# A change to a kernel

A Trainium2 kernel in raw Bass. Each change is traced through the code before it is run; then its result is given, and at the end why.

## The inputs

From the reference program:

~~~python
kernel_name = 'mk_gnn_resnorm_d4_gnn_r32_60a571'
~~~

The reference program's inputs, by name, type and shape:

~~~text
x: float32 [3125, 256]
src: int32 [53125]
dst: int32 [53125]
edge_weight: float32 [53125]
L0_gnn_W: float32 [256, 256]
L0_gnn_b: float32 [256]
L1_gnn_W_rel: float32 [256, 256]
L1_gnn_b_rel: float32 [256]
L1_gnn_W_root: float32 [256, 256]
L2_gnn_W: float32 [4, 256, 64]
L2_gnn_att: float32 [4, 128]
L3_gnn_W: float32 [256, 256]
L3_gnn_b: float32 [256]
~~~

## The kernel

This version passes the check below. Parts that the changes do not touch are left out, as marked.

~~~python
from contextlib import ExitStack
import numpy as np
import concourse.bass as bass
from concourse import mybir
ALU = mybir.AluOpType
ACT = mybir.ActivationFunctionType
AX_X = mybir.AxisListType.X
F32 = mybir.dt.float32
BF16 = mybir.dt.bfloat16
I32 = mybir.dt.int32
P = 128
WIN = 48
KC = 5
SLOTS = 5
BIG = 1e30
EPS = 1e-5
SLOPE = 0.01
NEG = -1000.0
LO, HI = 64, 50
def gnn_program(nc, x, src, dst, edge_weight, w0, b0, w_rel, b_rel, w_root, w_att, att, w3, b3, out):
    N, D = x.shape
    E = src.shape[0]
    H, _, F = w_att.shape
    EP = max(p for p in range(1, P + 1) if E % (p * KC * SLOTS) == 0)
    GROUPS = E // (EP * KC)
    TURNS = GROUPS // SLOTS
    NT = -(-N // P)
    TT = NT // SLOTS
    NPAD = NT * P
    LAST = N - (NT - 1) * P
    assert NT % SLOTS == 0 and NPAD - N >= WIN and LO * HI == NPAD and D == 2 * P
    FH = F + 1
    ZG = H * FH + 2 * H
    ES, ED = H * FH, H * FH + H
    HW = H * WIN
    SWEEPS = -(-N // WIN)
    ctx = ExitStack()
    with ctx:
        def sb(name, shape, dt=F32):
            return ctx.enter_context(nc.sbuf_tensor(name, shape, dt))
        def sem(name):
            return ctx.enter_context(nc.semaphore(name))
        tables = [nc.dram_tensor(f"table{L}", (NPAD, ZG if L == 2 else D), F32, kind="Internal").ap()
# ... lines 44 to 46 left out
        iota_w = sb("iota_w", [P, WIN])
        iota_lo = sb("iota_lo", [P, LO])
        iota_hi = sb("iota_hi", [P, HI])
        ident = sb("ident", [P, P])
        ones = sb("ones", [P, P])
# ... lines 52 to 83 left out
        ring = sb("ring", [P, SLOTS * KC * ZG])
        rows = ring[:, :].rearrange("p (s c z) -> p s c z", s=SLOTS, c=KC)
        at = 0
        def carve(k, w):
            nonlocal at
            v = ring[:, at:at + SLOTS * k * w].rearrange("p (s k w) -> p s k w", s=SLOTS, k=k)
            at += SLOTS * k * w
            return v
        xn = carve(1, D)
        stg = carve(H, P)
        xnT = carve(2, P)
        zt = carve(1, ZG)
        assert at <= SLOTS * KC * ZG
        idx = sb("idx", [EP, SLOTS, KC], I32)
        rel = sb("rel", [EP, SLOTS, KC])
        hot = sb("hot", [EP, SLOTS, KC, WIN])
        pen = sb("pen", [EP, 2, KC, WIN])
        val_all = sb("val", [P, 3 * KC * HW])
        val = val_all[0:EP, :].rearrange("p (a c w) -> p a c w", a=3, c=KC)
        prob = sb("prob", [EP, 2, KC, HW])
        vmax = sb("vmax", [EP, HW])
        hotT = sb("hotT", [WIN, KC, EP])
        edw = sb("edw", [WIN, SLOTS, H])
        lg = sb("lg", [EP, 4, KC, H])
        mg = sb("mg", [2 * WIN, 2])
        dg = sb("dg", [2 * WIN, 2, 2 * WIN])
        mnew = sb("mnew", [P, HW])
        dm = sb("dm", [P, HW])
        resc = sb("resc", [P, 2, HW])
        pre = val_all[:, 0:SLOTS * D].rearrange("p (s f) -> p s f", s=SLOTS)
        stats = sb("stats", [P, SLOTS, 6])
        mv = sb("mv", [P, SLOTS, 2])
        std = sb("std", [P, SLOTS, 1])
        rstd = sb("rstd", [P, SLOTS, 1])
        den = sb("den", [P, SLOTS, 3, H])
        oh_lo = prob[:, 0, :, :].rearrange("p c w -> p (c w)").bitcast(BF16)[:, 0:5 * KC * LO].rearrange(
            "p (s c l) -> p s c l", s=5, c=KC)
        oh_hi = prob[:, 1, :, :].rearrange("p c w -> p (c w)").bitcast(BF16)[:, 0:5 * KC * HI].rearrange(
            "p (s c l) -> p s c l", s=5, c=KC)
        att_b = rows[:, 3, 0:H, 0:2 * F]
        lo_f, hi_f, lo_i, dst_i = (big2[0:EP, 2 * NPAD + j * GROUPS * KC:2 * NPAD + (j + 1) * GROUPS * KC].rearrange(
            "p (g k) -> p g k", g=GROUPS) for j in range(4))
        lo_i, dst_i = lo_i.bitcast(I32), dst_i.bitcast(I32)
        banks = [ctx.enter_context(nc.psum_tensor(f"bank{i}", [P, 512], F32)) for i in range(8)]
        sum_banks = (banks[0], banks[1], banks[7])
        hotT_banks = (banks[2], banks[3])
        ed_bank, vmaxT_bank, mb_bank = banks[4], banks[5], banks[6]
        ld_edges = sem("ld_edges")
        ld_w = sem("ld_w")
        ld_x = sem("ld_x")
        s_const = sem("s_const")
        s_dve = sem("s_dve")
        s_x24 = sem("s_x24")
# ... lines 137 to 154 left out
        e_stg, e_y, e_u, e_v, e_st, e_mv, e_std, e_rstd, e_xn, e_T, e_Tc, e_z, e_zc, e_r, e_done = (
            sem(f"e_{n}") for n in ("stg", "y", "u", "v", "st", "mv", "std", "rstd", "xn", "T", "Tc", "z", "zc", "r", "done"))
        layers = []
        for L in range(4):
# ... lines 159 to 170 left out
        def tile_cols(t):
            return bass.ds(t * P, P)
        block = ctx.enter_context(nc.Block())
        @block.sync
        def _(sp):
# ... lines 176 to 180 left out
            for a, d in ((w0_sb, w0), (w3_sb, w3)):
                sp.dma_start(a[:], d.rearrange("(k p) o -> p k o", p=P)).then_inc(ld_w, 16)
            sp.dma_start(rows[:, 0, 0:2, 0:D], w_rel.rearrange("(k p) i -> p k i", p=P)).then_inc(ld_w, 16)
            sp.dma_start(rows[:, 1, 0:2, 0:D], w_root.rearrange("(k p) i -> p k i", p=P)).then_inc(ld_w, 16)
            for k in range(2):
                sp.dma_start(rows[:, 2, k, 0:D].rearrange("p (h f) -> p h f", h=H),
# ... lines 187 to 195 left out
            def write_table(L, done, source, width):
                e = 0 if L == 1 else L * NT
                tv = tables[L + 1].rearrange("(t p) f -> p t f", p=P)
                for q in range(TT):
                    sp.wait_ge(done, e + SLOTS * (q + 1))
                    sp.dma_start(tv[:, SLOTS * q:SLOTS * (q + 1), :],
                                 source[:, :, 0, 0:width]).then_inc(layers[L + 1]["table_written"], 16)
# ... lines 203 to 205 left out
            for L in range(4):
# ... lines 207 to 209 left out
                with sp.Fori(0, nsw) as r:
# ... lines 211 to 213 left out
                    with sp.Fori(0, TURNS) as q:
                        for s in range(SLOTS):
# ... lines 216 to 219 left out
                            if L == 2:
                                base = sp.value_load(base_i[0:1, bass.ds(q * SLOTS + s, 1)], min_val=0, max_val=NPAD - WIN)
                                sp.wait_ge(y["ed_ps"], i + 1)
                                sp.dma_start(edw[:, s, :], tables[2][bass.ds(base, WIN), ED:ED + H]).then_inc(edw_loaded[s], 16)
                if L < 3:
                    write_table(L, e_zc if L == 1 else e_xn, zt if L == 1 else xn, ZG if L == 1 else D)
# ... lines 226 to 234 left out
        def _(pool):
# ... lines 236 to 239 left out
            nc.gpsimd.iota(ident[:], [[1, P]], base=0, channel_multiplier=-1,
                           allow_small_or_imprecise_dtypes=True).then_inc(s_const, 1)
            pool.wait_ge(s_sweeps, 1)
            nsw = pool.value_load(nsw_i[0:1, 0:1], min_val=1, max_val=SWEEPS)
            for L in range(4):
# ... lines 245 to 249 left out
                elif L != 2:
                    pool.wait_ge(e_done, NT if L == 1 else 2 * NT)
                with pool.Fori(0, nsw) as r:
                    with pool.Fori(0, TURNS) as q:
# ... lines 254 to 262 left out
        def _(act):
            act.wait_ge(s_deg, 1)
            nc.scalar.activation(dinv[:], deg[:], ACT.Sqrt).then_inc(s_sqd, 1)
            for q in range(TT):
                for s in range(SLOTS):
                    t = q * SLOTS + s
                    act.wait_ge(s_xsT, t + 1)
                    nc.scalar.copy(xsT[:, :, t * P:(t + 1) * P],
                                   banks[t % 4][:, 0:2 * P].rearrange("p (k n) -> p k n", k=2)).then_inc(s_xsc, 1)
            act.wait_ge(s_sweeps, 1)
            nsw = act.value_load(nsw_i[0:1, 0:1], min_val=1, max_val=SWEEPS)
            def attention_turn(y, r, q):
                for step in range(SLOTS + 3):
                    if step < SLOTS:
                        s = step
                        i = r * GROUPS + q * SLOTS + s
                        act.wait_ge(y["hotT_ps"], i + 1)
                        act.wait_ge(y["ed_ps"], i + SLOTS)
                        nc.scalar.copy(hotT[:, 0:3, :], hotT_banks[0][0:WIN, 0:3 * EP].rearrange("p (c e) -> p c e", c=3))
                        nc.scalar.copy(hotT[:, 3:5, :],
                                       hotT_banks[1][0:WIN, 0:2 * EP].rearrange("p (c e) -> p c e", c=2)).then_inc(y["hotT_ready"], 1)
                    if step >= 3:
                        s = step - 3
                        i = r * GROUPS + q * SLOTS + s
                        act.wait_ge(y["dm_ready"], i + 1)
                        act.wait_ge(y["accmul"], i + 1)
                        nc.scalar.activation(resc[:, s % 2, :], dm[:, :], ACT.Exp).then_inc(y["resc_ready"], 1)
                        act.wait_ge(y["shifted"], i + 1)
                        act.wait_ge(y["slot_free"], i + SLOTS - 1)
                        nc.scalar.activation(prob[:, s % 2, :, :], val[:, s % 3, :, :], ACT.Exp).then_inc(y["prob_ready"], 1)
            for L in range(4):
                y = layers[L]
                if L == 2:
                    with act.Fori(0, nsw) as r:
                        with act.Fori(0, TURNS) as q:
                            attention_turn(y, r, q)
                def turn_of(q, first, e=L * NT):
                    for s in range(SLOTS):
# ... lines 301 to 303 left out
                        if not first:
                            act.wait_ge(e_y, e + t - SLOTS + 1)
                        if L == 2:
                            nc.scalar.copy(stg[0:FH, s, :, :], acc_h[0:FH, :, tile_cols(t)]).then_inc(e_stg, 1)
                        else:
                            nc.scalar.copy(stg[:, s, 0:2, :], acc[:, :, tile_cols(t)]).then_inc(e_stg, 1)
                    for s in range(SLOTS):
                        t = q * SLOTS + s
                        act.wait_ge(e_mv, e + t + 1)
                        nc.scalar.activation(std[:, s, :], mv[:, s, 1:2], ACT.Sqrt, bias=epsc[:, :]).then_inc(e_std, 1)
                    for s in range(SLOTS):
                        t = q * SLOTS + s
                        if L in (1, 2):
                            act.wait_ge(e_xn, e + t + 1)
                            ins = nc.scalar.copy(x_sb[:, bass.ds(t, 1), :].rearrange("p a f -> p (a f)"), xn[:, s, 0, :])
                            if L == 2:
                                ins.then_inc(e_done, 1)
                        if L in (0, 1):
                            act.wait_ge(e_T, e + t + 1)
                            if not first:
                                act.wait_ge(e_z, e + t - SLOTS + 1)
                            nc.scalar.copy(xnT[:, s, :, :], banks[s][:, 2 * P:4 * P].rearrange("p (k n) -> p k n", k=2)).then_inc(e_Tc, 1)
                    if L == 1:
                        for s in range(SLOTS):
                            t = q * SLOTS + s
                            act.wait_ge(e_z, e + t + 1)
                            if not first and s == 0:
                                act.wait_ge(layers[2]["table_written"], 16 * q)
                            zp = banks[5 + s % 3][:, 0:ZG]
                            nc.scalar.copy(zt[:, s, 0, 0:H * FH].rearrange("p (h f) -> p h f", h=H)[:, :, 0:F],
                                           zp[:, 0:H * FH].rearrange("p (h f) -> p h f", h=H)[:, :, 0:F])
                            nc.scalar.copy(zt[:, s, 0, ES:ZG], zp[:, ES:ZG]).then_inc(e_zc, 1)
                act.wait_ge(sums_done, L + 1)
                turn_of(0, True)
                with act.Fori(1, TT) as q:
                    turn_of(q, False)
        @block.vector
        def _(dve):
            n = [0]
            def link(ins):
                n[0] += 1
                ins.then_inc(s_dve, 1)
                dve.wait_ge(s_dve, n[0])
            V = nc.vector
# ... lines 348 to 360 left out
            V.tensor_reduce(gmin[:], dstf[:], AX_X, ALU.min)
            V.tensor_reduce(gmax[:], dstf[:], AX_X, ALU.max).then_inc(s_gm, 1)
            dve.wait_ge(s_gmT, 1)
            V.tensor_reduce(cmin[:], banks[4][0:GROUPS, 0:EP], AX_X, ALU.min)
            link(V.tensor_reduce(cmax[:], banks[4][0:GROUPS, EP:2 * EP], AX_X, ALU.max))
            link(V.tensor_tensor(cspan[:], cmax[:], cmin[:], ALU.subtract))
            V.tensor_scalar(dgmin[:, 0, :], ident[0:GROUPS, 0:GROUPS], cmin[:, 0:1], None, ALU.mult)
            V.tensor_scalar(dgmin[:, 1, :], ident[0:GROUPS, 0:GROUPS], cspan[:, 0:1], None, ALU.mult).then_inc(s_dg, 1)
            dve.wait_ge(s_bb, 1)
            V.tensor_copy(bmin[:], banks[5][:, 0:GROUPS])
# ... lines 371 to 394 left out
            for m, w in enumerate((wrelT, wrootT)):
                dve.wait_ge(s_wT, m + 1)
                V.tensor_copy(w[:].rearrange("p k o -> p (k o)"), banks[6 + m][:, :]).then_inc(s_wTc, 1)
            dve.wait_ge(s_cnt, GROUPS + SLOTS)
            cnt = banks[4][0:LO, 0:HI].rearrange("p (t b) -> p b t", b=2)
# ... lines 400 to 405 left out
            for t in range(NT):
                V.tensor_scalar(xs_sb[:, t, :], x_sb[:, t, :], dinv[:, t:t + 1], None, ALU.mult).then_inc(s_xs, 1)
            V.memset(rel[:, 0, :], 0.0).then_inc(ring_free, 1)
            dve.wait_ge(s_sweeps, 1)
            nsw = dve.value_load(nsw_i[0:1, 0:1], min_val=1, max_val=SWEEPS)
            def hots(y, L, i, g, s):
                dve.wait_ge(y["slot_free"], i + 1)
                V.tensor_scalar(rel[:, s, :], dstf[:, bass.ds(g, 1), :].rearrange("p a k -> p (a k)"),
                                base_f[0:EP, bass.ds(g, 1)], None, ALU.subtract).then_inc(y["relok"], 1)
                dve.wait_ge(y["relok"], i + 1)
                ins = V.tensor_tensor(hot[:, s], iota_w[0:EP, :].unsqueeze(1).to_broadcast([EP, KC, WIN]),
                                      rel[:, s, :].unsqueeze(2).to_broadcast([EP, KC, WIN]), ALU.is_equal)
                if L in (1, 3):
                    ins.then_inc(y["onehot"], 1)
                    dve.wait_ge(y["onehot"], i + 1)
                    ins = V.tensor_tensor(hot[:, s], hot[:, s],
                                          wgt[:, bass.ds(g, 1), :].rearrange("p a k -> p (a k)").unsqueeze(2).to_broadcast(
                                              [EP, KC, WIN]), ALU.mult)
                ins.then_inc(y["hot_ready"], 1)
            def attention_turn(y, r, q):
                bases = {}
                for step in range(SLOTS + 4):
                    if step < SLOTS:
                        s = step
                        i = r * GROUPS + q * SLOTS + s
                        hots(y, 2, i, q * SLOTS + s, s)
                        dve.wait_ge(y["hot_ready"], i + 1)
                        V.tensor_scalar(pen[:, s % 2], hot[:, s], 1.0, 3 * BIG, ALU.subtract, ALU.mult).then_inc(y["pen_ready"], 1)
                    if 1 <= step < SLOTS + 1:
                        s = step - 1
                        i = r * GROUPS + q * SLOTS + s
                        dve.wait_ge(y["gathered"][s], 16 * KC * (r * TURNS + q + 1))
                        dve.wait_ge(y["ed_ps"], i + SLOTS + 1)
                        V.tensor_tensor(lg[:, 0], rows[0:EP, s, :, ES:ES + H],
                                        ed_bank[0:EP, 0:KC * H].rearrange("p (c h) -> p c h", c=KC), ALU.add).then_inc(y["lg"], 1)
                        dve.wait_ge(y["lg"], 4 * i + 2)
                        V.scalar_tensor_tensor(out=lg[:, 1], in0=lg[:, 0], scalar=SLOPE, in1=lg[:, 0], op0=ALU.mult,
                                               op1=ALU.max).then_inc(y["lg"], 1)
                        dve.wait_ge(y["lg"], 4 * i + 3)
                        V.tensor_scalar(lg[:, 2], lg[:, 1], 0.0, NEG, ALU.is_equal, ALU.mult).then_inc(y["lg"], 1)
                        dve.wait_ge(y["lg"], 4 * i + 4)
                        V.tensor_tensor(lg[:, 3], lg[:, 1], lg[:, 2], ALU.add).then_inc(y["lg"], 1)
                        dve.wait_ge(y["lg"], 4 * i + 5)
                        dve.wait_ge(y["pen_ready"], i + 1)
                        dve.wait_ge(y["prob_ready"], i + 1 if s >= 2 else i + 2)
                        V.tensor_tensor(val[:, s % 3].rearrange("p c (h w) -> p c h w", h=H),
                                        pen[:, s % 2].unsqueeze(2).to_broadcast([EP, KC, H, WIN]),
                                        lg[:, 3].unsqueeze(3).to_broadcast([EP, KC, H, WIN]), ALU.add).then_inc(y["val_ready"], 1)
                        dve.wait_ge(y["val_ready"], i + 1)
                        dve.wait_ge(y["vmaxT"], i + 1)
                        V.tensor_reduce(vmax[:], val[:, s % 3].rearrange("p c w -> p w c"), AX_X, ALU.max).then_inc(y["vmax_ready"], 1)
                    if 2 <= step < SLOTS + 2:
                        s = step - 2
                        i = r * GROUPS + q * SLOTS + s
                        dve.wait_ge(y["vmaxT"], i + 2)
                        V.tensor_reduce(mg[:], vmaxT_bank[0:2 * WIN, 0:2 * EP].rearrange("p (k e) -> p k e", k=2), AX_X,
                                        ALU.max).then_inc(y["mg_ready"], 1)
                        dve.wait_ge(y["mg_ready"], i + 2)
                        dve.wait_ge(y["mb"], i + 1)
                        V.tensor_tensor(dg[:], ident[0:2 * WIN, 0:2 * WIN].unsqueeze(1).to_broadcast([2 * WIN, 2, 2 * WIN]),
                                        mg[:].unsqueeze(2).to_broadcast([2 * WIN, 2, 2 * WIN]), ALU.mult).then_inc(y["dg_ready"], 1)
                    if 3 <= step < SLOTS + 3:
                        s = step - 3
                        i = r * GROUPS + q * SLOTS + s
                        bases[s] = dve.value_load(base_i[0:1, bass.ds(q * SLOTS + s, 1)], min_val=0, max_val=NPAD - WIN)
                        rwin = runmax[:, :, bass.ds(bases[s], WIN)]
                        new = mnew[:].rearrange("p (h w) -> p h w", h=H)
                        dve.wait_ge(y["mb"], i + 2)
                        dve.wait_ge(y["rm_ready"], i + 1)
                        V.tensor_tensor(new, rwin, mb_bank[:, 0:HW].rearrange("p (h w) -> p h w", h=H),
                                        ALU.max).then_inc(y["mnew_ready"], 1)
                        dve.wait_ge(y["mnew_ready"], i + 2)
                        dve.wait_ge(y["resc_ready"], i + 1)
                        V.tensor_tensor(dm[:].rearrange("p (h w) -> p h w", h=H), rwin, new, ALU.subtract).then_inc(y["dm_ready"], 1)
                        V.tensor_tensor(val[:, s % 3], val[:, s % 3], mnew[0:EP].unsqueeze(1).to_broadcast([EP, KC, HW]),
                                        ALU.subtract).then_inc(y["shifted"], 1)
                        dve.wait_ge(y["dm_ready"], i + 1)
                        V.tensor_scalar(rwin, new, -BIG, None, ALU.max).then_inc(y["rm_ready"], 1)
                    if step >= 4:
                        s = step - 4
                        i = r * GROUPS + q * SLOTS + s
                        awin = acc_h[0:FH, :, bass.ds(bases[s], WIN)]
                        dve.wait_ge(y["resc_ready"], i + 2)
                        dve.wait_ge(y["added"], i + SLOTS)
                        V.tensor_tensor(awin, awin, resc[0:FH, s % 2].rearrange("p (h w) -> p h w", h=H), ALU.mult).then_inc(y["accmul"], 1)
                        dve.wait_ge(y["accmul"], i + 3)
                        dve.wait_ge(y["slot_free"], i + SLOTS + 1)
                        V.tensor_tensor(awin, awin, sum_banks[s % 3][0:FH, 0:HW].rearrange("p (h w) -> p h w", h=H),
                                        ALU.add).then_inc(y["added"], 1)
            for L in range(4):
                y = layers[L]
                link(V.tensor_copy(base_f[:], bmin[:]))
                dve.wait_ge(y["table_written"], 16 * TT)
                if L == 2:
                    V.memset(big1[:, :], 0.0)
                    link(V.memset(big2[:, :], -BIG))
                else:
                    link(V.memset(acc, 0.0))
                with dve.Fori(0, nsw) as r:
                    V.tensor_scalar(base_i[:], base_f[:], float(NPAD - WIN), None, ALU.min).then_inc(y["based"], 1)
                    dve.wait_ge(y["based"], r + 1)
                    dve.sem_inc(held, 1)
                    with dve.Fori(0, TURNS) as q:
                        if L != 2:
                            for s in range(SLOTS):
                                g = q * SLOTS + s
                                i = r * GROUPS + g
                                hots(y, L, i, g, s)
                                base = dve.value_load(base_i[0:1, bass.ds(g, 1)], min_val=0, max_val=NPAD - WIN)
                                dve.wait_ge(y["slot_free"], i + SLOTS + 1)
                                dve.wait_ge(y["added"], i + SLOTS)
                                win = acc[:, :, bass.ds(base, WIN)]
                                V.tensor_tensor(win, win, banks[s][:, 0:2 * WIN].rearrange("p (k n) -> p k n", k=2),
                                                ALU.add).then_inc(y["added"], 1)
                        else:
                            attention_turn(y, r, q)
                    V.tensor_scalar(base_f[:], base_f[:], float(WIN), None, ALU.add).then_inc(y["moved"], 1)
                    dve.wait_ge(y["moved"], r + 1)
                def turn_of(q, first, e=L * NT):
                    def tile_of(a, t):
                        return a[:, bass.ds(t, 1), :].rearrange("p a f -> p (a f)")
                    if L == 0:
                        for s in range(SLOTS):
# ... lines 529 to 531 left out
                            V.tensor_tensor(stg[:, s, 0:2, :], acc[:, :, tile_cols(t)], xsT[:, :, tile_cols(t)],
                                            ALU.add).then_inc(e_stg, 1)
                    for s in range(SLOTS):
                        t = q * SLOTS + s
# ... lines 536 to 541 left out
                        if L == 0:
                            V.scalar_tensor_tensor(out=u, in0=yp, scalar=dinv[:, bass.ds(t, 1)], in1=bias[:, 0, :],
                                                   op0=ALU.mult, op1=ALU.add).then_inc(e_v, 1)
                            dve.wait_ge(e_v, t + 1)
                            ins = V.scalar_tensor_tensor(out=u, in0=u, scalar=0.0, in1=xt, op0=ALU.max, op1=ALU.add)
                        elif L == 1:
                            ins = V.tensor_tensor(u, yp, xt, ALU.add)
                        elif L == 2:
# ... lines 550 to 553 left out
                            dve.wait_ge(e_v, NT + 5 * t + 2)
                            V.tensor_tensor(den[:, s, 1, :], den[:, s, 0, :], den[:, s, 2, :], ALU.add).then_inc(e_v, 1)
                            dve.wait_ge(e_v, NT + 5 * t + 3)
                            V.reciprocal(den[:, s, 0, :], den[:, s, 1, :]).then_inc(e_v, 1)
                            dve.wait_ge(e_v, NT + 5 * t + 4)
                            V.tensor_tensor(u.rearrange("p (h f) -> p h f", h=H), hp[:, :, 0:F],
                                            den[:, s, 0, :].unsqueeze(2).to_broadcast([P, H, F]), ALU.mult).then_inc(e_v, 1)
                            dve.wait_ge(e_v, NT + 5 * t + 5)
                            ins = V.tensor_tensor(u, u, xt, ALU.add)
                        else:
                            V.tensor_tensor(u, yp, bias[:, 2, :], ALU.add).then_inc(e_v, 1)
                            dve.wait_ge(e_v, 6 * NT + t + 1)
                            ins = V.scalar_tensor_tensor(out=u, in0=u, scalar=0.0, in1=xt, op0=ALU.max, op1=ALU.add)
# ... lines 567 to 580 left out
                    for s in range(SLOTS):
                        t = q * SLOTS + s
                        dve.wait_ge(e_rstd, e + t + 1)
                        if not first:
                            if s == 0:
                                dve.wait_ge(out_written if L == 3 else layers[L + 1]["table_written"] if L != 1 else e_zc,
                                            t if L == 1 else 16 * q)
                            if L == 0:
# ... lines 589 to 591 left out
                        V.tensor_scalar(xn[:, s, 0, :], pre[:, s, :], mv[:, s, 0:1], rstd[:, s, :], ALU.subtract,
                                        ALU.mult).then_inc(e_xn, 1)
                    if L == 0:
                        for s in range(SLOTS):
                            t = q * SLOTS + s
                            dve.wait_ge(e_z, e + t + 1)
                            V.tensor_tensor(pre[:, s, :], banks[5 + s % 3][:, 0:D], bias[:, 1, :], ALU.add).then_inc(e_r, 1)
                        for s in range(SLOTS):
                            t = q * SLOTS + s
                            dve.wait_ge(e_r, t + 1)
                            V.tensor_tensor(tile_of(x_sb, t), pre[:, s, :], xn[:, s, 0, :], ALU.add).then_inc(e_done, 1)
                dve.wait_ge(y["added"], nsw * GROUPS + SLOTS)
                if L == 0:
                    dve.wait_ge(s_xsc, NT)
# ... lines 606 to 612 left out
        def _(pe):
            mm = nc.tensor.matmul
            T = nc.tensor.transpose
            pe.wait_ge(s_gm, 1)
            T(banks[4][0:GROUPS, 0:EP], gmin[:], ident[0:EP, 0:EP])
            T(banks[4][0:GROUPS, EP:2 * EP], gmax[:], ident[0:EP, 0:EP]).then_inc(s_gmT, 1)
            pe.wait_ge(s_dg, 1)
            mm(banks[5][:, 0:2 * GROUPS], ones[0:GROUPS, :], dgmin[:].rearrange("p a g -> p (a g)"),
               start=True, stop=True).then_inc(s_bb, 1)
            pe.wait_ge(s_sweeps, 1)
            mm(banks[4][0:LO, 0:LO], zeros[:], zeros[:], start=True, stop=True)
# ... lines 624 to 638 left out
            for t in range(NT):
# ... lines 640 to 642 left out
                for k in range(2):
                    ins = T(banks[t % 4][:, k * P:(k + 1) * P], xs_sb[:, t, k * P:(k + 1) * P], ident[:, :])
                ins.then_inc(s_xsT, 1)
            pe.wait_ge(s_xsc, NT)
            def attention_products(y, r, q):
                for step in range(SLOTS + 3):
                    if step < SLOTS:
                        s = step
                        i = r * GROUPS + q * SLOTS + s
                        pe.wait_ge(y["hot_ready"], i + 1)
                        pe.wait_ge(y["hotT_ready"], i + 1)
                        pe.sem_inc(held, 1)
                        for c in range(KC):
                            b, at_ = (0, c) if c < 3 else (1, c - 3)
                            ins = T(hotT_banks[b][0:WIN, at_ * EP:(at_ + 1) * EP], hot[:, s, c, :], ident[0:EP, 0:EP])
                        ins.then_inc(y["hotT_ps"], 1)
                        pe.wait_ge(y["hotT_ready"], i + 2)
                        pe.wait_ge(edw_loaded[s], 16 * (r * TURNS + q + 1))
                        pe.wait_ge(y["lg"], 4 * i + 1)
                        for c in range(KC):
                            ins = mm(ed_bank[0:EP, c * H:(c + 1) * H], hotT[:, c, :], edw[:, s, :], start=True, stop=True)
                        ins.then_inc(y["ed_ps"], 1)
                    if 1 <= step < SLOTS + 1:
                        s = step - 1
                        i = r * GROUPS + q * SLOTS + s
                        pe.wait_ge(y["vmax_ready"], i + 1)
                        pe.wait_ge(y["mg_ready"], i + 1)
                        for k in range(2):
                            ins = T(vmaxT_bank[0:2 * WIN, k * EP:(k + 1) * EP], vmax[:, k * 2 * WIN:(k + 1) * 2 * WIN],
                                    ident[0:EP, 0:EP])
                        ins.then_inc(y["vmaxT"], 1)
                    if 2 <= step < SLOTS + 2:
                        s = step - 2
                        i = r * GROUPS + q * SLOTS + s
                        pe.wait_ge(y["dg_ready"], i + 1)
                        pe.wait_ge(y["mnew_ready"], i + 1)
                        mm(mb_bank[:, 0:HW], ones[0:2 * WIN, :], dg[:].rearrange("p k w -> p (k w)"),
                           start=True, stop=True).then_inc(y["mb"], 1)
                    if step >= 3:
                        s = step - 3
                        i = r * GROUPS + q * SLOTS + s
                        pe.wait_ge(y["prob_ready"], i + 4)
                        pe.wait_ge(y["added"], i + SLOTS - 1)
                        for h in range(H):
                            for c in range(KC):
                                ins = mm(sum_banks[s % 3][0:FH, h * WIN:(h + 1) * WIN], rows[0:EP, s, c, h * FH:(h + 1) * FH],
                                         prob[:, s % 2, c, h * WIN:(h + 1) * WIN], start=(c == 0), stop=(c == KC - 1))
                        ins.then_inc(y["slot_free"], 1)
            nsw = pe.value_load(nsw_i[0:1, 0:1], min_val=1, max_val=SWEEPS)
            for L in range(4):
                y = layers[L]
                if L:
                    pe.wait_ge(e_xn, L * NT)
                pe.sem_inc(y["slot_free"], SLOTS)
                pe.sem_inc(y["added"], SLOTS)
                if L == 2:
                    for credit, first in ((y["ed_ps"], SLOTS), (y["hotT_ready"], 1), (y["lg"], 1), (y["prob_ready"], 3), (y["vmaxT"], 1),
                                          (y["mg_ready"], 1), (y["mb"], 1), (y["mnew_ready"], 1), (y["rm_ready"], 1),
                                          (y["resc_ready"], 1), (y["accmul"], 2)):
                        pe.sem_inc(credit, first)
                with pe.Fori(0, nsw) as r:
                    with pe.Fori(0, TURNS) as q:
                        if L != 2:
                            for s in range(SLOTS):
                                i = r * GROUPS + q * SLOTS + s
                                pe.wait_ge(y["hot_ready"], i + 1)
                                pe.wait_ge(y["added"], i + 1)
                                pe.wait_ge(y["gathered"][s], 16 * KC * (r * TURNS + q + 1))
                                for k in range(2):
                                    for c in range(KC):
                                        ins = mm(banks[s][:, k * WIN:(k + 1) * WIN], rows[0:EP, s, c, k * P:(k + 1) * P],
                                                 hot[:, s, c, :], start=(c == 0), stop=(c == KC - 1))
                                ins.then_inc(y["slot_free"], 1)
                        else:
                            attention_products(y, r, q)
                def turn_of(q, first, e=L * NT):
# ... lines 719 to 731 left out
                    if L in (0, 1):
# ... lines 733 to 740 left out
                        for s in range(SLOTS):
                            t = q * SLOTS + s
                            pe.wait_ge(e_Tc, e + t + 1)
                            if s >= 3:
                                pe.wait_ge(e_r if L == 0 else e_zc, t - 2)
                            elif not first:
                                pe.wait_ge(e_r if L == 0 else e_zc, q * SLOTS)
                            w, width = (wrootT, D) if L == 0 else (wz, ZG)
                            for k in range(2):
# ... lines 750 to 754 left out
_INS = ["x", "src", "dst", "edge_weight", "L0_gnn_W", "L0_gnn_b", "L1_gnn_W_rel", "L1_gnn_b_rel", "L1_gnn_W_root",
        "L2_gnn_W", "L2_gnn_att", "L3_gnn_W", "L3_gnn_b"]
def kernel(**inputs):
# ... lines 758 to 761 left out
    for name in _INS:
        a = np.ascontiguousarray(inputs[name])
        arrays[f"in_{name}"] = a
        args.append(nc.dram_tensor(f"in_{name}", a.shape, mybir.dt.from_np(a.dtype), kind="ExternalInput").ap())
    args.append(nc.dram_tensor("out_x", arrays["in_x"].shape, F32, kind="ExternalOutput").ap())
# ... lines 767 to 770 left out
~~~

## The check

Each version is built for the chip and then run in the instruction-level simulator with its race detector on. The run must end, and the outputs must be finite and agree with the reference within bounds. A version can fail by a data race, a semaphore race, a deadlock, NaN or inf, wrong values, a read of memory that it has not written, or a refusal by the build. The simulator fills memory that was never written with NaN and refuses most reads of bytes that still belong to an earlier tile.

## Change 1, to the kernel above

~~~diff
--- before.py
+++ after.py
@@ -97,7 +97,6 @@
         idx = sb("idx", [EP, SLOTS, KC], I32)
         rel = sb("rel", [EP, SLOTS, KC])
         hot = sb("hot", [EP, SLOTS, KC, WIN])
-        pen = sb("pen", [EP, 2, KC, WIN])
         val_all = sb("val", [P, 3 * KC * HW])
         val = val_all[0:EP, :].rearrange("p (a c w) -> p a c w", a=3, c=KC)
         prob = sb("prob", [EP, 2, KC, HW])
@@ -107,9 +106,7 @@
         lg = sb("lg", [EP, 4, KC, H])
         mg = sb("mg", [2 * WIN, 2])
         dg = sb("dg", [2 * WIN, 2, 2 * WIN])
-        mnew = sb("mnew", [P, HW])
         dm = sb("dm", [P, HW])
-        resc = sb("resc", [P, 2, HW])
         pre = val_all[:, 0:SLOTS * D].rearrange("p (s f) -> p s f", s=SLOTS)
         stats = sb("stats", [P, SLOTS, 6])
         mv = sb("mv", [P, SLOTS, 2])
@@ -125,9 +122,14 @@
             "p (g k) -> p g k", g=GROUPS) for j in range(4))
         lo_i, dst_i = lo_i.bitcast(I32), dst_i.bitcast(I32)
         banks = [ctx.enter_context(nc.psum_tensor(f"bank{i}", [P, 512], F32)) for i in range(8)]
-        sum_banks = (banks[0], banks[1], banks[7])
-        hotT_banks = (banks[2], banks[3])
-        ed_bank, vmaxT_bank, mb_bank = banks[4], banks[5], banks[6]
+        sum_banks = (banks[0], banks[1])
+        hotT_bank, ed_bank, vmaxT_bank, max_bank, resc_bank, v_bank = banks[2:8]
+        hotT_spots = [(hotT_bank, c * EP) for c in range(KC - 1)] + [(ed_bank, 0)]
+        ed_ps = ed_bank[0:EP, P:P + KC * H]
+        new = max_bank[:, 0:HW].rearrange("p (h w) -> p h w", h=H)
+        resc = resc_bank[0:FH, 0:HW].rearrange("p (h w) -> p h w", h=H)
+        iota_v = v_bank[0:EP, 0:WIN]
+        pen = v_bank[0:EP, WIN:WIN + KC * WIN].rearrange("p (c w) -> p c w", c=KC)
         ld_edges = sem("ld_edges")
         ld_w = sem("ld_w")
         ld_x = sem("ld_x")
@@ -278,18 +280,18 @@
                         i = r * GROUPS + q * SLOTS + s
                         act.wait_ge(y["hotT_ps"], i + 1)
                         act.wait_ge(y["ed_ps"], i + SLOTS)
-                        nc.scalar.copy(hotT[:, 0:3, :], hotT_banks[0][0:WIN, 0:3 * EP].rearrange("p (c e) -> p c e", c=3))
-                        nc.scalar.copy(hotT[:, 3:5, :],
-                                       hotT_banks[1][0:WIN, 0:2 * EP].rearrange("p (c e) -> p c e", c=2)).then_inc(y["hotT_ready"], 1)
+                        nc.scalar.copy(hotT[:, 0:KC - 1, :], hotT_bank[0:WIN, 0:(KC - 1) * EP].rearrange(
+                            "p (c e) -> p c e", c=KC - 1))
+                        nc.scalar.copy(hotT[:, KC - 1, :], ed_bank[0:WIN, 0:EP]).then_inc(y["hotT_ready"], 1)
                     if step >= 3:
                         s = step - 3
                         i = r * GROUPS + q * SLOTS + s
-                        act.wait_ge(y["dm_ready"], i + 1)
-                        act.wait_ge(y["accmul"], i + 1)
-                        nc.scalar.activation(resc[:, s % 2, :], dm[:, :], ACT.Exp).then_inc(y["resc_ready"], 1)
                         act.wait_ge(y["shifted"], i + 1)
                         act.wait_ge(y["slot_free"], i + SLOTS - 1)
                         nc.scalar.activation(prob[:, s % 2, :, :], val[:, s % 3, :, :], ACT.Exp).then_inc(y["prob_ready"], 1)
+                        act.wait_ge(y["dm_ready"], i + 1)
+                        act.wait_ge(y["accmul"], i + 1)
+                        nc.scalar.activation(resc_bank[:, 0:HW], dm[:, :], ACT.Exp).then_inc(y["resc_ready"], 1)
             for L in range(4):
                 y = layers[L]
                 if L == 2:
@@ -413,31 +415,25 @@
                 V.tensor_scalar(rel[:, s, :], dstf[:, bass.ds(g, 1), :].rearrange("p a k -> p (a k)"),
                                 base_f[0:EP, bass.ds(g, 1)], None, ALU.subtract).then_inc(y["relok"], 1)
                 dve.wait_ge(y["relok"], i + 1)
-                ins = V.tensor_tensor(hot[:, s], iota_w[0:EP, :].unsqueeze(1).to_broadcast([EP, KC, WIN]),
+                ins = V.tensor_tensor(pen if L in (1, 3) else hot[:, s], iota_v.unsqueeze(1).to_broadcast([EP, KC, WIN]),
                                       rel[:, s, :].unsqueeze(2).to_broadcast([EP, KC, WIN]), ALU.is_equal)
                 if L in (1, 3):
                     ins.then_inc(y["onehot"], 1)
                     dve.wait_ge(y["onehot"], i + 1)
-                    ins = V.tensor_tensor(hot[:, s], hot[:, s],
+                    ins = V.tensor_tensor(hot[:, s], pen,
                                           wgt[:, bass.ds(g, 1), :].rearrange("p a k -> p (a k)").unsqueeze(2).to_broadcast(
                                               [EP, KC, WIN]), ALU.mult)
                 ins.then_inc(y["hot_ready"], 1)
             def attention_turn(y, r, q):
                 bases = {}
                 for step in range(SLOTS + 4):
-                    if step < SLOTS:
-                        s = step
-                        i = r * GROUPS + q * SLOTS + s
-                        hots(y, 2, i, q * SLOTS + s, s)
-                        dve.wait_ge(y["hot_ready"], i + 1)
-                        V.tensor_scalar(pen[:, s % 2], hot[:, s], 1.0, 3 * BIG, ALU.subtract, ALU.mult).then_inc(y["pen_ready"], 1)
                     if 1 <= step < SLOTS + 1:
                         s = step - 1
                         i = r * GROUPS + q * SLOTS + s
                         dve.wait_ge(y["gathered"][s], 16 * KC * (r * TURNS + q + 1))
                         dve.wait_ge(y["ed_ps"], i + SLOTS + 1)
                         V.tensor_tensor(lg[:, 0], rows[0:EP, s, :, ES:ES + H],
-                                        ed_bank[0:EP, 0:KC * H].rearrange("p (c h) -> p c h", c=KC), ALU.add).then_inc(y["lg"], 1)
+                                        ed_ps.rearrange("p (c h) -> p c h", c=KC), ALU.add).then_inc(y["lg"], 1)
                         dve.wait_ge(y["lg"], 4 * i + 2)
                         V.scalar_tensor_tensor(out=lg[:, 1], in0=lg[:, 0], scalar=SLOPE, in1=lg[:, 0], op0=ALU.mult,
                                                op1=ALU.max).then_inc(y["lg"], 1)
@@ -449,11 +445,17 @@
                         dve.wait_ge(y["pen_ready"], i + 1)
                         dve.wait_ge(y["prob_ready"], i + 1 if s >= 2 else i + 2)
                         V.tensor_tensor(val[:, s % 3].rearrange("p c (h w) -> p c h w", h=H),
-                                        pen[:, s % 2].unsqueeze(2).to_broadcast([EP, KC, H, WIN]),
+                                        pen.unsqueeze(2).to_broadcast([EP, KC, H, WIN]),
                                         lg[:, 3].unsqueeze(3).to_broadcast([EP, KC, H, WIN]), ALU.add).then_inc(y["val_ready"], 1)
                         dve.wait_ge(y["val_ready"], i + 1)
                         dve.wait_ge(y["vmaxT"], i + 1)
                         V.tensor_reduce(vmax[:], val[:, s % 3].rearrange("p c w -> p w c"), AX_X, ALU.max).then_inc(y["vmax_ready"], 1)
+                    if step < SLOTS:
+                        s = step
+                        i = r * GROUPS + q * SLOTS + s
+                        hots(y, 2, i, q * SLOTS + s, s)
+                        dve.wait_ge(y["hot_ready"], i + 1)
+                        V.tensor_scalar(pen, hot[:, s], 1.0, 3 * BIG, ALU.subtract, ALU.mult).then_inc(y["pen_ready"], 1)
                     if 2 <= step < SLOTS + 2:
                         s = step - 2
                         i = r * GROUPS + q * SLOTS + s
@@ -469,15 +471,13 @@
                         i = r * GROUPS + q * SLOTS + s
                         bases[s] = dve.value_load(base_i[0:1, bass.ds(q * SLOTS + s, 1)], min_val=0, max_val=NPAD - WIN)
                         rwin = runmax[:, :, bass.ds(bases[s], WIN)]
-                        new = mnew[:].rearrange("p (h w) -> p h w", h=H)
                         dve.wait_ge(y["mb"], i + 2)
                         dve.wait_ge(y["rm_ready"], i + 1)
-                        V.tensor_tensor(new, rwin, mb_bank[:, 0:HW].rearrange("p (h w) -> p h w", h=H),
-                                        ALU.max).then_inc(y["mnew_ready"], 1)
-                        dve.wait_ge(y["mnew_ready"], i + 2)
+                        V.tensor_tensor(new, rwin, new, ALU.max).then_inc(y["mnew_ready"], 1)
+                        dve.wait_ge(y["mnew_ready"], i + 1)
                         dve.wait_ge(y["resc_ready"], i + 1)
                         V.tensor_tensor(dm[:].rearrange("p (h w) -> p h w", h=H), rwin, new, ALU.subtract).then_inc(y["dm_ready"], 1)
-                        V.tensor_tensor(val[:, s % 3], val[:, s % 3], mnew[0:EP].unsqueeze(1).to_broadcast([EP, KC, HW]),
+                        V.tensor_tensor(val[:, s % 3], val[:, s % 3], max_bank[0:EP, 0:HW].unsqueeze(1).to_broadcast([EP, KC, HW]),
                                         ALU.subtract).then_inc(y["shifted"], 1)
                         dve.wait_ge(y["dm_ready"], i + 1)
                         V.tensor_scalar(rwin, new, -BIG, None, ALU.max).then_inc(y["rm_ready"], 1)
@@ -487,14 +487,15 @@
                         awin = acc_h[0:FH, :, bass.ds(bases[s], WIN)]
                         dve.wait_ge(y["resc_ready"], i + 2)
                         dve.wait_ge(y["added"], i + SLOTS)
-                        V.tensor_tensor(awin, awin, resc[0:FH, s % 2].rearrange("p (h w) -> p h w", h=H), ALU.mult).then_inc(y["accmul"], 1)
-                        dve.wait_ge(y["accmul"], i + 3)
+                        V.tensor_tensor(awin, awin, resc, ALU.mult).then_inc(y["accmul"], 1)
+                        dve.wait_ge(y["accmul"], i + 2)
                         dve.wait_ge(y["slot_free"], i + SLOTS + 1)
-                        V.tensor_tensor(awin, awin, sum_banks[s % 3][0:FH, 0:HW].rearrange("p (h w) -> p h w", h=H),
+                        V.tensor_tensor(awin, awin, sum_banks[s % 2][0:FH, 0:HW].rearrange("p (h w) -> p h w", h=H),
                                         ALU.add).then_inc(y["added"], 1)
             for L in range(4):
                 y = layers[L]
                 link(V.tensor_copy(base_f[:], bmin[:]))
+                V.tensor_copy(iota_v, iota_w[0:EP, :])
                 dve.wait_ge(y["table_written"], 16 * TT)
                 if L == 2:
                     V.memset(big1[:, :], 0.0)
@@ -649,18 +650,18 @@
                     if step < SLOTS:
                         s = step
                         i = r * GROUPS + q * SLOTS + s
+                        pe.wait_ge(y["lg"], 4 * i + 1)
                         pe.wait_ge(y["hot_ready"], i + 1)
                         pe.wait_ge(y["hotT_ready"], i + 1)
                         pe.sem_inc(held, 1)
                         for c in range(KC):
-                            b, at_ = (0, c) if c < 3 else (1, c - 3)
-                            ins = T(hotT_banks[b][0:WIN, at_ * EP:(at_ + 1) * EP], hot[:, s, c, :], ident[0:EP, 0:EP])
+                            bank, col = hotT_spots[c]
+                            ins = T(bank[0:WIN, col:col + EP], hot[:, s, c, :], ident[0:EP, 0:EP])
                         ins.then_inc(y["hotT_ps"], 1)
                         pe.wait_ge(y["hotT_ready"], i + 2)
                         pe.wait_ge(edw_loaded[s], 16 * (r * TURNS + q + 1))
-                        pe.wait_ge(y["lg"], 4 * i + 1)
                         for c in range(KC):
-                            ins = mm(ed_bank[0:EP, c * H:(c + 1) * H], hotT[:, c, :], edw[:, s, :], start=True, stop=True)
+                            ins = mm(ed_bank[0:EP, P + c * H:P + (c + 1) * H], hotT[:, c, :], edw[:, s, :], start=True, stop=True)
                         ins.then_inc(y["ed_ps"], 1)
                     if 1 <= step < SLOTS + 1:
                         s = step - 1
@@ -675,17 +676,17 @@
                         s = step - 2
                         i = r * GROUPS + q * SLOTS + s
                         pe.wait_ge(y["dg_ready"], i + 1)
-                        pe.wait_ge(y["mnew_ready"], i + 1)
-                        mm(mb_bank[:, 0:HW], ones[0:2 * WIN, :], dg[:].rearrange("p k w -> p (k w)"),
+                        pe.wait_ge(y["rm_ready"], i + 1)
+                        mm(max_bank[:, 0:HW], ones[0:2 * WIN, :], dg[:].rearrange("p k w -> p (k w)"),
                            start=True, stop=True).then_inc(y["mb"], 1)
                     if step >= 3:
                         s = step - 3
                         i = r * GROUPS + q * SLOTS + s
                         pe.wait_ge(y["prob_ready"], i + 4)
-                        pe.wait_ge(y["added"], i + SLOTS - 1)
+                        pe.wait_ge(y["added"], i + SLOTS if s == 0 else i + SLOTS - 1)
                         for h in range(H):
                             for c in range(KC):
-                                ins = mm(sum_banks[s % 3][0:FH, h * WIN:(h + 1) * WIN], rows[0:EP, s, c, h * FH:(h + 1) * FH],
+                                ins = mm(sum_banks[s % 2][0:FH, h * WIN:(h + 1) * WIN], rows[0:EP, s, c, h * FH:(h + 1) * FH],
                                          prob[:, s % 2, c, h * WIN:(h + 1) * WIN], start=(c == 0), stop=(c == KC - 1))
                         ins.then_inc(y["slot_free"], 1)
             nsw = pe.value_load(nsw_i[0:1, 0:1], min_val=1, max_val=SWEEPS)
@@ -697,8 +698,8 @@
                 pe.sem_inc(y["added"], SLOTS)
                 if L == 2:
                     for credit, first in ((y["ed_ps"], SLOTS), (y["hotT_ready"], 1), (y["lg"], 1), (y["prob_ready"], 3), (y["vmaxT"], 1),
-                                          (y["mg_ready"], 1), (y["mb"], 1), (y["mnew_ready"], 1), (y["rm_ready"], 1),
-                                          (y["resc_ready"], 1), (y["accmul"], 2)):
+                                          (y["mg_ready"], 1), (y["mb"], 1), (y["rm_ready"], 1),
+                                          (y["resc_ready"], 1), (y["accmul"], 1)):
                         pe.sem_inc(credit, first)
                 with pe.Fori(0, nsw) as r:
                     with pe.Fori(0, TURNS) as q:
~~~

### Trace

1. The diff in order.
- Buffers: SBUF `pen`, `mnew` and `resc` go.
- Banks: `sum_banks` becomes banks 0 and 1. `banks[2:8]` gives hotT=2, ed=3, vmaxT=4, max=5, resc=6, v=7. `iota_v` is bank 7 columns 0:48, and `pen` is bank 7 columns 48:288.
- ACT: the hotT copies read banks 2 and 3. The `prob` Exp now precedes the `resc` Exp, which writes bank 6.
- DVE `hots`: reads `iota_v`. L 1 and 3 stage the one-hot in `pen`.
- DVE attention: the hots block moves behind the val block, `new` is updated in place in bank 5, the `mnew_ready` wait is i+1, the `accmul` wait is i+2, and sums use `s % 2`.
- DVE layer head: adds `V.tensor_copy(iota_v, iota_w[0:EP, :])` before the `table_written` wait.
- PE: the `lg` wait moves earlier, the fifth transpose goes to bank 3, ed columns start at 128, max waits on `rm_ready`, and sums wait `added` i+SLOTS at s=0.
- Credits: `mnew_ready` is dropped and `accmul` becomes 1.

2. Shapes. `vmax` is transposed in two pieces of 96, so HW=192 and H=4. D=256 gives F=64, FH=65 and ZG=268. Four transposes take 4*EP <= 512 columns. In bank 3, 0:EP and 128:148 are disjoint. Pen ends at 288. Every range fits its 512-column bank.

3. Operand legality. Is any DVE instruction given two PSUM tensor inputs? is_equal takes `iota_v` with `rel` (SBUF); the multiply takes `pen` with `wgt`; val takes `pen` with `lg`; max takes `rwin` with `new`; the shift takes `val` with `max_bank`; awin takes `resc`. Each has one PSUM input, inside the Trainium skill's PSUM limit for VectorE. PSUM writes are F32, and GpSimd touches none of them. Legal.

4. Bank 3. Can the transpose of group i overwrite or collide with DVE's read of ed for i-1? PE now first waits `lg` >= 4i+1, with credit 1: i=0 needs 1, i=1 needs 5, which is all four lg steps of group 0. The ed read is the first of them, so it is closed. ACT's read of the fifth transpose ends before `hotT_ready` i+2, and PE waits for that before the ed matmuls. DVE reads after `ed_ps` i+SLOTS+1. Three engines, all ordered.

5. Does the moved hots block deadlock? DVE step 0 has no val block, so hots(0) runs; PE transposes, ACT copies, and PE makes ed(0). DVE step 1 does val(0), using `vmaxT` >= 1 by credit, then hots(1). PE step 1 needs `lg` 5 and hot(1), both from DVE step 1, then transposes vmax(0). DVE step 1 does not need PE step 1. DVE step 2 needs ed(1), which PE gives before its own step-1 vmax wait. In a middle turn, s=0 needs the previous turn's lg, finished in that turn. At step 5 there is only val(4). No cycle.

6. Single `pen` in L=2. val(i) reads `pen`, DVE waits `val_ready` i+1, then hots and the pen write for i+1 follow. In L 1 and 3, the multiply of i-1 reads `pen` before is_equal of i writes it. Between them the rel instruction runs and `relok` i+1 is waited for on DVE's strict FIFO queue, so the earlier reader has completed. Closed.

7. Bank 5 in place. PE's matmul for i waits `rm_ready` i+1 (credit 1), so rm of i-1 is done, and so are the `dm` and shift reads that DVE issued before it. DVE waits `mb` i+2 before `new`, then `mnew_ready` i+1. With its credit gone, that is exactly the completion of group i. PE mb(i) runs at step s+2 and rm(i-1) is made at DVE step s+2, after dg(i). Closed, no cycle.

8. Bank 6 and ACT order. resc(i) waits `accmul` i+1 (credit 1): multiply i-1 done. DVE multiplies i at step s+4 after `resc_ready` i+2. dm(i+1) earlier in that step waits `resc_ready` i+2, which is resc(i), needing only multiply(i-1) from the step before. `accmul` i+2 names multiply i itself. prob(i) waits `slot_free` i+4, that is sums(i-2), and needs no resc(i). Closed.

9. Sum banks. s=4 and the next turn's s=0 both use bank 0. PE waits `added` i+5 at s=0, so the add of i-1 is done. For s=1, bank 1 was last used by the previous s=3, which is i-3, and `added` i+4 covers through i-2. s=2 to 4 reuse i-2. Closed.

10. Bank 7 at the layer heads. Who else uses it? In `turn_of` of L 0 and 1, z goes to `banks[5 + s % 3]`, so s=2 uses bank 7. At the end of L=0, DVE waits `e_z` for every tile and itself reads `banks[5 + s % 3][:, 0:D]`; its L=1 copy comes behind that. At the L=3 head, L=2 has no z products (`if L in (0, 1)`); the remaining y lines of PE are left out.

11. The L=2 head. Is the L=1 z for the last turn finished when DVE writes `iota_v`? In L=1 DVE's last printed work is `xn` with `.then_inc(e_xn, 1)`. Only after it come PE's transpose (ACT waits `e_T`), ACT's `e_Tc`, PE's z behind `pe.wait_ge(e_Tc, e + t + 1)`, and ACT's reads `zp = banks[5 + s % 3][:, 0:ZG]` with `e_zc`. DVE's only wait on `e_zc` is at s==0 with value t=q*SLOTS, covering earlier turns. For q=TT-1 it proves tiles below NT-5, and tile NT-3 (s=2, bank 7) is not covered.

12. DVE then executes `link(V.tensor_copy(base_f[:], bmin[:]))`, which waits only on its own `s_dve`, and next the `iota_v` copy. The wait that would prove all `e_zc`, `dve.wait_ge(y["table_written"], 16 * TT)`, stands one line after the copy. write_table for L=1 waits `e_zc`, so that wait would have covered bank 7, but the write is already out.

13. Overlap: PE writes bank 7 columns 0:268 and ACT reads columns 0:256 and 260:268; DVE writes columns 0:48 on partitions 0:EP. Same bytes, same bank and quadrants, with no semaphore between. If z lands later, iota is also destroyed and L=2's is_equal compares against z. If DVE lands between z and ACT, `zt` gets iota values. Lines 606 to 612 (around the `turn_of` calls) and part of turn_of are left out; no printed line closes the gap.

14. Forecast: steps 3 to 9 close. The unordered `iota_v` write at the start of layer 2, against the last turn's z matmul and its ACT read in bank 7, is the only fault found. A race detector meets it before the damaged values reach the output comparison, so a data race is expected, with wrong values as its consequence.

Verdict before the run: it fails with a data race (chance of passing: 7 in 100).

### Result

The version failed with a data race.

~~~text
PsumBankConflict: PSUM bank conflict (core 0): PE WRITE(bank7) and the earlier DVE WRITE(bank7) both use PSUM bank 7, partitions 0-31, and nothing orders them: the earlier instruction is DVE instruction #1196 and engine PE is only synchronized with DVE instructions through #1194.
Prior Instruction I-2876 : DVE TensorCopy wait:S[s_dve]>=26 out=[dt.float32@bank7_set:[[512, 125], [1, 48]]] in=[dt.float32@iota_w_set:[[48, 125], [1, 48]]] 
Current Instruction I-4820 :  PE Matmult wait:S[e_zc]>=R[PE_tmp_4748] out=[dt.float32@bank7_set:[[512, 128], [1, 268]]] in=[dt.float32@wz_set:[[536, 128], [1, 268]], dt.float32@ring_set+4352:[[6700, 128], [1, 128]]] start_tensor_calc=True stop_tensor_calc=False tile_size=(128, 128) tile_position=(0, 0) 
~~~

## Trying a fix

Steps 11 to 13 found this fault: DVE #1196, behind `s_dve` 26, is the layer-2 `iota_v` copy, and the PE 268-column matmul is a layer-1 z in bank 7. The copy must follow `table_written`, which also covers ACT's reads.

~~~diff
--- before.py
+++ after.py
@@ -496,6 +496,6 @@
                 y = layers[L]
                 link(V.tensor_copy(base_f[:], bmin[:]))
+                dve.wait_ge(y["table_written"], 16 * TT)
                 V.tensor_copy(iota_v, iota_w[0:EP, :])
-                dve.wait_ge(y["table_written"], 16 * TT)
                 if L == 2:
                     V.memset(big1[:, :], 0.0)
~~~

`write_table` issues its last layer-1 DMA after `e_zc` reaches NT, so `table_written` proves every z matmul and ACT read done. The linked memset behind the copy still orders `iota_v` before `hots`. No count changes and no wait is added. The remaining risk is a second fault in layer 2 or 3, which the first stop hid; steps 3 to 9 find none, so passing is likely. Chance of passing: 88 in 100.

The patched version passed the check.

The run confirms that the moved copy closes the bank 7 conflict and that no second fault shows in the simulator; the patched version was not run on a chip. The patch cures the fault: `iota_v` is now filled behind a wait that proves the bank free, not merely out of the check's sight. It gives up only the chance for the copy to run before `table_written`, at every layer head. The z matmul's own lines and its `e_z` increment are among the left-out lines; that `e_zc` proves the matmul done rests on ACT's printed wait for `e_z` and on the pass.

## Why change 1 failed

The rule that decides the case comes from the check's message: two engines' accesses to one PSUM bank and the same partitions must be ordered. Before the change, `hots` read `iota_w` in SBUF, so DVE had no fill to make in a PSUM bank at a layer's head. A chip would be harmed too (not run): a late z overwrites `iota_v`, and the Trainium skill's PSUM page says that accesses of two engines to one bank and quadrant that overlap in time raise a collision error.

The trace in hindsight. The forecast was right, and steps 11 and 12 decided it. Step 13 has one false detail: "ACT reads columns 0:256 and 260:268". With H=4, FH=65 and F=64 the first copy reads 0:64, 65:129, 130:194 and 195:259. The overlap with 0:48 stands.

In step 8, "needing only multiply(i-1)" is too narrow: resc(i) also waits `dm_ready` i+1 and stands behind prob(i) in ACT's order, which waits `shifted` i+1 and `slot_free` i+4. None of these needs dm(i+1), so the step's conclusion stands.

Step 10 leaves out the set-up use `banks[6 + m]`, which DVE itself reads earlier. The patched version passed, so the simulator bears out the conclusions of steps 3 to 9. Step 10's L=3 head and step 13 rest partly on left-out lines.

To carry over. When data is moved from its own SBUF buffer into a PSUM bank that other phases reuse, check that its fill is ordered, by a chain of waits before the fill, after other engines' last writes and reads of that bank on the same partitions in the earlier phase.
